# A change to a kernel

A Trainium2 kernel in raw Bass. Each change is traced through the code before it is run; then its result is given, and at the end why.

## The inputs

From the reference program:

~~~python
kernel_name = 'mk_early_fusion_d1_tok_img1024_r4_4a8fe6'
~~~

The reference program's inputs, by name, type and shape:

~~~text
x: float32 [16, 3, 96, 96]
txt: float32 [16, 32, 256]
L0_tok_W: float32 [768, 256]
L0_tok_b: float32 [256]
L0_tok_cls_token: float32 [1, 1, 256]
L0_tok_pos_embedding: float32 [1, 37, 256]
L0_tok_gamma: float32 [256]
L0_tok_beta: float32 [256]
L0_attn_Wq: float32 [256, 256]
L0_attn_bq: float32 [256]
L0_attn_Wk: float32 [256, 256]
L0_attn_bk: float32 [256]
L0_attn_Wv: float32 [256, 256]
L0_attn_bv: float32 [256]
L0_attn_Wg: float32 [256, 256]
L0_attn_bg: float32 [256]
L0_attn_Wo: float32 [256, 256]
L0_attn_bo: float32 [256]
L0_attn_gamma: float32 [256]
L0_attn_beta: float32 [256]
L0_ffn_w1s: float32 [256, 1024]
L0_ffn_w2s: float32 [256, 1024]
L0_ffn_w3s: float32 [1024, 256]
L0_ffn_W1: float32 [8, 256, 1024]
L0_ffn_W2: float32 [8, 256, 1024]
L0_ffn_W3: float32 [8, 1024, 256]
L0_ffn_Wg: float32 [256, 8]
~~~

## The kernel

This version passes the check below. Parts that the changes do not touch are left out, as marked.

~~~python
from contextlib import ExitStack
import concourse.bass as bass
import numpy as np
from concourse import mybir
F32 = mybir.dt.float32
F32R = mybir.dt.float32r
I32 = mybir.dt.int32
ALU = mybir.AluOpType
ACT = mybir.ActivationFunctionType
AX = mybir.AxisListType
P = 128
EPS = 1e-5
# ... lines 13 to 18 left out
ROWS = 128
LATE = 2
RING = 3
# ... lines 22 to 33 left out
def constants(z):
    S = z["S"]
    n_thr = -(-z["T"] // ROWS)
    cols, parts = {}, []
    def put(name, a):
        full = np.zeros((P, a.shape[1]), np.float32)
        full[:a.shape[0]] = a
        at = sum(x.shape[1] for x in parts)
        cols[name] = (at, at + a.shape[1])
# ... lines 43 to 61 left out
def build(nc, a, out, z, cols):
    B, C, D, F, S, NC, NP, HP, HW, T = (z[k] for k in ("B", "C", "D", "F", "S", "NC", "NP", "HP", "HW", "T"))
    NG, SH, MAXR = z["NG"], z["SH_TILES"], z["MAX_ROUTED"]
# ... lines 65 to 69 left out
    HALF = F // 2
    FC = HALF // P
    WCOLS = KD * F
    E = E_ROUTED
    NTHR = cols["thr"][1] - cols["thr"][0]
    EARLY = SH - LATE
    AGAIN = E + 1
    xs = nc.dram_tensor("xs", ((SH + MAXR) * ROWS, D), F32, kind="Internal").ap()
    ys = nc.dram_tensor("ys", ((EARLY + MAXR) * ROWS, D), F32, kind="Internal").ap()
    hs = nc.dram_tensor("hs", (SH * ROWS, D), F32, kind="Internal").ap()
    row_d = nc.dram_tensor("row_d", (SH * ROWS, 1), I32, kind="Internal").ap()
    with ExitStack() as ctx:
        base = -(-nc.sbuf_base // 64) * 64
        part = 3 * WCOLS * 4
        slots = [[base + 2 * k * part, base + 2 * (k + 1) * part] for k in range(RING)]
        kept = [slots[-1][1], nc.sbuf_usable_end]
        def sb(name, shape, dt=F32, at=kept):
            size = -(-int(np.prod(shape[1:])) * 4 // 64) * 64
            assert at[0] + size <= at[1], f"no room for {name}: {at}"
            at[0] += size
            return nc.alloc_sbuf_tensor_at(name, shape, dt, offset=at[0] - size)
        def ps(name, shape):
            return ctx.enter_context(nc.psum_tensor(name, shape, F32))
        def sem(name):
            return ctx.enter_context(nc.semaphore(name))
        const = sb("const", [P, max(c[1] for c in cols.values())])
        w_parts = sb("w_parts", [P, RING, 2, 3 * WCOLS], F32R, at=[slots[0][0], slots[-1][1]])
        w_hi, w_lo = w_parts[:, :, 0, :], w_parts[:, :, 1, :]
        raw = [sb(f"raw{m}", [P, WCOLS]) for m in range(3)]
# ... lines 99 to 105 stand in the diff
            return const[0:n, lo:hi]
        rest = list(kept)
        early = [list(rest), slots[1], slots[0]]
        def front_sb(name, shape, dt=F32):
            size = -(-int(np.prod(shape[1:])) * 4 // 64) * 64
            at = next(x for x in early if x[0] + size <= x[1])
            return sb(name, shape, dt, at=at)
        def late_sb(name, shape, dt=F32):
            return sb(name, shape, dt, at=slots[2])
        eps = late_sb("eps", [P, 1])
        tick = late_sb("tick", [1, 5])
        img = sb("img", [QR, C, PATCH * HW], at=slots[0])
        img_p = sb("img_p", [QR, C, PATCH * HW], at=slots[0])
        pt = front_sb("pt", [P, KX, B * NP])
        w_tok = front_sb("w_tok", [P, KX, D])
        zero = front_sb("zero", [P, D])
        w_q, w_k, w_v, w_g, w_o = (front_sb(n, [P, KD, D]) for n in ("w_q", "w_k", "w_v", "w_g", "w_o"))
        w_r = late_sb("w_r", [P, KD, E])
        vec_rows = front_sb("vec_rows", [6 * KD, P])
        vec = late_sb("vec", [P, 6 * KD])
        row_bias = front_sb("row_bias", [NC, D])
        gam_b = front_sb("gam_b", [NC, D])
        bet_b = front_sb("bet_b", [NC, D])
        bv_b = front_sb("bv_b", [S, D])
        bo_b = late_sb("bo_b", [S, D])
        tokT_all = front_sb("tokT_all", [P, KD, B, NC])
        tokT = front_sb("tokT", [P, KD, GB, S])
        tok = front_sb("tok", [NC, GB, D])
        xn = front_sb("xn", [S, GB, D])
# ... lines 135 to 165 left out
        pos = late_sb("pos", [S, B, E])
        posm = late_sb("posm", [S, B, E])
        row_f = late_sb("row_f", [S, B])
        ord_c = late_sb("ord_c", [1, MAXR, E])
        tab_f = late_sb("tab_f", [1, ROWS_AT + MAXR])
        first = late_sb("first", [1, MAXR])
        second = late_sb("second", [1, MAXR])
        beyond = late_sb("beyond", [1, MAXR])
        back = late_sb("back", [1, 1])
        rear = list(rest)
        xr = sb("xr", [ROWS, D], at=rear)
        xT_hi = sb("xT_hi", [P, KD, ROWS], F32R, at=rear)
        xT_lo = sb("xT_lo", [P, KD, ROWS], F32R, at=rear)
        gl = sb("gl", [ROWS, 2, HALF], at=rear)
        hid = sb("hid", [ROWS, 2, HALF], at=rear)
        hT_hi = sb("hT_hi", [P, 2, FC, ROWS], F32R, at=rear)
        hT_lo = sb("hT_lo", [P, 2, FC, ROWS], F32R, at=rear)
        y_sb = sb("y_sb", [ROWS, D], at=rear)
        row_t = sb("row_t", [ROWS, SH], I32, at=rear)
        h_fl = sb("h_fl", [ROWS, SH, D], at=rear)
        tail = [base + (E - 1) % RING * 2 * part, base + ((E - 1) % RING + 1) * 2 * part]
        ysh = sb("ysh", [ROWS, EARLY, D], at=tail)
        yg = sb("yg", [ROWS, SH, D], at=tail)
        pS = ps("pS", [P, 4, 512])
        pT = ps("pT", [P, 2, 512])
        pV = ps("pV", [P, 2, 512])
        pU = [(pS[:, 0, :], pS[:, 1, :]), (pS[:, 2, :], pS[:, 3, :])]
        pH = [pT[:, 0, :], pT[:, 1, :]]
# ... lines 194 to 200 stand in the diff
            scattered wsp_hi wsp_hi3 wsp_lo12 wsp_lo3 xr_in xt xhi xlo u0 u1 g0 g1 hid0 hid1 tr0 tr1 hi0 hi1 lo0 lo1 count_ok
            y_mm y_ev y_st row_in h_in ysh_in gathered sum1 sum2 sum3 late_out gathered_late out_st""".split()
        s = {n: sem(n) for n in names}
        for n in lns:
            for k in ("st", "mv", "sd", "r", "nmr"):
                s[f"{n}_{k}"] = sem(f"{n}_{k}")
        x_in = a["x"]
        tokens = xs[0:T, :].rearrange("(b t) d -> t b d", t=S)
        block = ctx.enter_context(nc.Block())
        @block.sync
        def _(sp):
            sp.dma_start(const[:, :], a["const"]).then_inc(s["const_in"], 16)
            for r in range(HP):
                sp.dma_start(img[r * B:(r + 1) * B, :, :],
                             x_in[:, :, r * PATCH:(r + 1) * PATCH, :].rearrange("b c r w -> b c (r w)")).then_inc(s["img_in"], 16)
            for n, v in enumerate(("tok_b", "bq", "bk", "bg", "ga", "ba")):
                sp.dma_start(vec_rows[n * KD:(n + 1) * KD, :],
                             a[v].rearrange("(m p) -> m p", p=P)).then_inc(s["vecs_in"], 16)
            sp.dma_start(w_tok[:, :, :], a["tok_W"].rearrange("(k p) n -> p k n", p=P)).then_inc(s["rest_in"], 16)
            sp.dma_start(row_bias[:, :], a["pos"][0]).then_inc(s["rest_in"], 16)
            sp.dma_start(tok[0:1, 0, :], a["cls"][0]).then_inc(s["rest_in"], 16)
            sp.dma_start(gam_b[:, :], a["tg"].partition_broadcast(NC)).then_inc(s["rest_in"], 16)
            sp.dma_start(bet_b[:, :], a["tb"].partition_broadcast(NC)).then_inc(s["rest_in"], 16)
            sp.dma_start(bv_b[:, :], a["bv"].partition_broadcast(S)).then_inc(s["rest_in"], 16)
            sp.dma_start(bo_b[:, :], a["bo"].partition_broadcast(S)).then_inc(s["rest_in"], 16)
            sp.dma_start(h[NC:S, :, :], a["txt"].rearrange("b t d -> t b d")).then_inc(s["txt_in"], 16)
            for w, v in ((w_q, "Wq"), (w_k, "Wk"), (w_v, "Wv"), (w_g, "Wg"), (w_o, "Wo"), (w_r, "Wr")):
                sp.dma_start(w[:, :, :], a[v].rearrange("(k p) n -> p k n", p=P)).then_inc(s["attn_in"], 16)
# ... lines 229 to 234 stand in the diff
            full = SH - 1
# ... lines 236 to 261 stand in the diff
            sp.wait_ge(s["last_st"], 16)
            sp.dma_start(ysh[:, :, :], ys[0:EARLY * ROWS, :].rearrange("(c p) d -> p c d", p=ROWS)).then_inc(s["ysh_in"], 16)
            flat = out.rearrange("b t d -> (b t) d")
            def store(c):
                n = min(ROWS, T - c * ROWS)
                sp.dma_start(flat[c * ROWS:c * ROWS + n, :], h_fl[0:n, c, :]).then_inc(s["out_st"], 16)
            for j in range(LATE - 1):
                sp.wait_ge(s["late_out"], j + 1)
                store(EARLY + j)
            for c in range(EARLY):
                sp.wait_ge(s["sum2"], c + 1)
                store(c)
            sp.wait_ge(s["late_out"], LATE)
            store(SH - 1)
            sp.wait_ge(s["out_st"], 16 * SH)
# ... lines 277 to 290 stand in the diff
            n = MAXR - E
            pool.dma_start(ys[(EARLY + E) * ROWS:, :].rearrange("(c p) d -> p c d", p=P),
                           zero[:, :].unsqueeze(1).to_broadcast([P, n, D])).then_inc(s["zero_y"], 16)
            def residual_bias(g):
                pool.wait_ge(s["ht_ok"], g + 1)
                pool.wait_ge(s["h2_st"], 16 * g)
                pool.wait_ge(s["xn2_ok"], g)
                pool.tensor_tensor(h2[:, :, :], h[:, bass.ds(g * GB, GB), :],
                                   bo_b[:, :].unsqueeze(1).to_broadcast([S, GB, D]), ALU.add).then_inc(s["hb_ok"], 1)
            def lower(k, m, slot):
                pool.wait_ge(s["wsp_hi"], 2 * k + m + 1)
                w = slice(m * WCOLS, (m + 1) * WCOLS)
                lo, hi = w_lo[:, slot, w], w_hi[:, slot, w]
                if not isinstance(k, int):
                    lo, hi = (x.rearrange("p a n -> p (a n)") for x in (lo, hi))
                pool.tensor_tensor(lo, raw[m][:, :], hi.bitcast(F32), ALU.subtract).then_inc(s["wsp_lo12"], 1)
            def x4(g):
# ... lines 308 to 334 stand in the diff
                x4(i + 1)
                residual_bias(i)
            residual_bias(NG - 1)
            pool.wait_ge(s["rows_ok"], 1)
            pool.wait_ge(s["xn2_cp"], 16 * NG)
            pool.wait_ge(s["zero_out"], 32)
            for b in range(B):
                pool.indirect_dma_start(out=xs, out_offset=bass.IndirectOffsetOnAxis(ap=rows_sb[0:S, 0, b:b + 1], axis=0),
                                        in_=h[0:S, b, :], in_offset=None).then_inc(s["scattered"], 16)
            pool.dma_start(row_d[0:T, :].rearrange("(b t) o -> t (b o)", t=S), rows_sb[0:S, 1, :],
                           allow_slow_non_contiguous=True).then_inc(s["row_st"], 16)
            pool.wait_ge(s["row_st"], 16)
            full, rest_rows = T // ROWS, T % ROWS
            pool.dma_start(row_t[:, 0:full], row_d[0:full * ROWS, :].rearrange("(c p) o -> p (c o)", p=ROWS),
# ... lines 349 to 360 stand in the diff
                n = min(ROWS, T - c * ROWS)
                pool.indirect_dma_start(out=yg[0:n, c, :], out_offset=None, in_=ys,
                                        in_offset=bass.IndirectOffsetOnAxis(ap=row_t[0:n, c:c + 1], axis=0))\
                    .then_inc(s["gathered_late" if c >= EARLY else "gathered"], 16)
        @block.tensor
        def _(pe):
            ident = cst("ident")
            def mm(o, l, r, start, stop):
                return pe.matmul(o, l, r, start=start, stop=stop)
            banks = [pS[:, r, :] for r in range(4)] + [pT[:, 0, :], pT[:, 1, :], pV[:, 0, :], pV[:, 1, :]]
            def x1():
                for j in range(2 * KX):
                    pe.wait_ge(s["imgp_dve"], 1)
                    if j >= 2 * KX // C:
                        pe.wait_ge(s["imgp_act"], 1)
                    if j >= 4 * KX // C:
                        pe.wait_ge(s["imgp_dve"], 2)
                    if j >= 8:
                        pe.wait_ge(s["pt_act"] if j % 2 == 0 else s["pt_dve"], (j - 8) // 2 + 1)
                    k = j // 2
                    for q in range(HP // 2):
                        wp = j % 2 * (HP // 2) + q
                        at = wp * PATCH * PATCH + (k % 2) * P
                        last = pe.transpose(banks[j % 8][:, q * QR:(q + 1) * QR], img_p[:, k // 2, at:at + P],
                                            ident[0:QR, 0:QR])
                    last.then_inc(s["xtr"], 1)
            def x2(banks, batches, ks):
                b0, b1 = batches
                for k in ks:
# ... lines 390 to 396 left out
            def x3(g):
                if isinstance(g, int) and g == 0:
                    pe.wait_ge(s["emb0_act"], 1)
                    pe.wait_ge(s["emb0_dve"], 1)
# ... lines 401 to 413 left out
            def x6(g):
                pe.wait_ge(s["xn_ok"], g + 1)
                if not isinstance(g, int) or g > 1:
# ... lines 417 to 488 left out
            def y6_transpose(g, last=False):
                pe.wait_ge(s["xn2_ok"], g + 1)
                pe.wait_ge(s["v_ok"], min(g + 2, NG) if isinstance(g, int) else g + 2)
                if last:
                    pe.wait_ge(s["lg_ok"], g)
                elif isinstance(g, int) and g == NG - 2:
# ... lines 495 to 505 left out
            def x_transpose(t, bank):
                pe.wait_ge(s["xr_in"], 16 * t + 16)
                for m in range(KD):
                    last = pe.transpose(bank[:, m * ROWS:(m + 1) * ROWS], xr[:, m * P:(m + 1) * P], ident)
                last.then_inc(s["xt"], 1)
            def weights_ready(k):
                pe.wait_ge(s["wsp_hi"], 2 * k + 2)
                pe.wait_ge(s["wsp_lo12"], 2 * k + 2)
# ... lines 514 to 516 left out
            def up(hf, slot, name):
                for k in range(KD):
                    xh, xl = xT_hi[:, k, :], xT_lo[:, k, :]
                    for part, st, w in ((xh, True, w_hi), (xh, False, w_lo), (xl, False, w_hi)):
                        for j in range(2):
                            at = j * WCOLS + k * F + hf * HALF
                            last = mm(pU[hf][j], part, w[:, slot, at:at + HALF],
                                      k == 0 and st, k == KD - 1 and part is xl)
                last.then_inc(s[name], 1)
            pe.wait_ge(s["const_in"], 16)
            pe.wait_ge(s["vecs_in"], 96)
# ... lines 528 to 530 left out
            pe.wait_ge(s["rest_in"], 112)
# ... lines 532 to 538 left out
            pe.wait_ge(s["attn_in"], 96)
# ... lines 540 to 555 left out
            with pe.Fori(1, NG - 1) as i:
# ... lines 557 to 587 left out
            def slot(t, e, at, e1, at1, counting=False, ahead=True, final=False, late=0):
# ... lines 589 to 602 left out
                pe.wait_ge(s["wsp_lo3"], e1 + 1)
                if late:
                    pe.wait_ge(s["late_out"], late)
                else:
                    pe.wait_ge(s["y_ev"], t - 1)
# ... lines 608 to 615 left out
            slot(1, 0, 0, 0, 0, counting=True)
            with pe.Fori(2, EARLY) as t:
                slot(t, 0, 0, 0, 0)
            pe.wait_ge(s["tab_ok"], 1)
            nt = pe.value_load(tab[0:1, LAST:LAST + 1], min_val=EARLY + E - 1, max_val=EARLY + MAXR - 1) + 1
            with pe.Fori(EARLY, nt) as t:
                e1 = pe.value_load(tab[0:1, bass.ds(t - EARLY, 1)], min_val=0, max_val=E)
                e = pe.value_load(tab[0:1, bass.ds(t - EARLY + 1, 1)], min_val=1, max_val=E)
                slot(t, e, bass.ds(e % RING, 1), e1, bass.ds(e1 % RING, 1))
            slot(nt, AGAIN, AGAIN % RING, E, E % RING)
            for j in range(1, LATE):
                slot(nt + j, AGAIN, AGAIN % RING, AGAIN, AGAIN % RING, ahead=j < LATE - 1, late=j - 1)
            slot(nt + LATE, AGAIN, AGAIN % RING, AGAIN, AGAIN % RING, final=True, late=LATE - 1)
        @block.scalar
        def _(act):
            def deviation(name, n, g):
                l = lns[name]
                act.wait_ge(s[name + "_mv"], g + 1)
                act.activation(l["sd"][0:n, :], l["mv"][0:n, :, 1], ACT.Sqrt, bias=eps[0:n, :]).then_inc(s[name + "_sd"], 1)
            def norm(name, src, dst, done, n, g):
                l = lns[name]
                act.wait_ge(s[name + "_nmr"], g + 1)
                for b in range(GB):
                    last = act.activation(dst[:, b, :], src(b), ACT.Identity, bias=l["nmr"][0:n, b:b + 1],
                                          scale=l["r"][0:n, b:b + 1])
                last.then_inc(s[done], 1)
            def regroup(c):
                act.wait_ge(s["img_in"], 16 * HP)
                act.activation(img_p[:, c, :].rearrange("q (wp r v) -> q wp r v", r=PATCH, v=PATCH),
                           img[:, c, :].rearrange("q (r wp v) -> q wp r v", r=PATCH, v=PATCH), ACT.Copy).then_inc(s["imgp_act"], 1)
            def x1():
                for j in range(0, 2 * KX, 2):
                    act.wait_ge(s["xtr"], j + 1)
                    act.activation(pt[:, j // 2, 0:XH], ([pS[:, r, :] for r in range(4)] + [pT[:, 0, :], pT[:, 1, :],
                                   pV[:, 0, :], pV[:, 1, :]])[j % 8][:, 0:XH], ACT.Copy).then_inc(s["pt_act"], 1)
            def embedded(m, n_mm, src, batches, dst, done):
                b0, b1 = batches
                act.wait_ge(s["tokmm"], n_mm)
                act.activation(dst.rearrange("p b (hp wp) -> p wp hp b", wp=HP),
# ... lines 655 to 664 stand in the diff
                else:
                    hi = w_hi[:, bass.ds(k % RING, 1), w].rearrange("p a n -> p (a n)")
                act.activation(hi, raw[m][:, :], ACT.Copy).then_inc(s["wsp_hi"], 1)
            def x2(g):
                act.wait_ge(s["tok_t"], g)
                act.activation(tokT[:, :, :, 0:NC], tokT_all[:, :, bass.ds(g * GB, GB), :], ACT.Copy).then_inc(s["tokT_ok"], 1)
            def x4(g):
                norm("lt", lambda b: tok[:, b, :], tok, "tn_ok", NC, g)
            def x5(g):
                act.wait_ge(s["xn_t"], 2 * g)
                norm("lx", lambda b: h[:, bass.ds(g * GB + b, 1), :].rearrange("t b d -> t (b d)"), xn, "xn_ok", S, g)
            def x6(g):
                act.wait_ge(s["xn_t"], 2 * g + 1)
                act.wait_ge(s["g_mm"], 2 * g)
                act.activation(xnT[:, 0, :], pT[:, 0, 0:GS], ACT.Copy).then_inc(s["xnT_act"], 1)
            def x7_keys(g):
                act.wait_ge(s["sc"], 2 * GB * g)
                for m in range(KD):
                    act.wait_ge(s["k_mm"], 2 * g + m + 1)
                    last = act.activation(kT[:, m, :], pS[:, m, 0:GS], ACT.Identity, bias=vec[:, 2 * KD + m:2 * KD + m + 1])
                last.then_inc(s["k_ok"], 1)
            def x7_gate(g):
                act.wait_ge(s["u_ok"], g)
                for m in range(KD):
                    act.wait_ge(s["g_mm"], 2 * g + m + 1)
                    last = act.activation(gate[:, m, :], pS[:, 2 + m, 0:GS], ACT.Sigmoid,
                                          bias=vec[:, 3 * KD + m:3 * KD + m + 1])
                last.then_inc(s["g_ok"], 1)
# ... lines 693 to 712 left out
            def y5(g):
# ... lines 714 to 718 left out
                act.dma_start(hrows[:, bass.ds(g * GB, GB), :], h2[:, :, :]).then_inc(s["h2_st"], 16)
                act.wait_ge(s["xn2_ok"], g + 1)
                act.dma_start(tokens[:, bass.ds(g * GB, GB), :], xn2[:, :, :]).then_inc(s["xn2_st"], 16)
                act.dma_start(h[0:S, bass.ds(g * GB, GB), :], xn2[:, :, :]).then_inc(s["xn2_cp"], 16)
# ... lines 723 to 728 left out
            def y6_logits(g):
                act.wait_ge(s["lg_mm"], g + 1)
                act.activation(lg[:, bass.ds(g * GB, GB), :].rearrange("t b e -> t (b e)"), pT[0:S, 0, 0:GB * E],
                               ACT.Copy).then_inc(s["lg_ok"], 1)
            def load_rows(block):
                act.dma_start(xr[:, :], xs[bass.ds(block * ROWS, ROWS), :]).then_inc(s["xr_in"], 16)
            def x_hi(t, bank):
                act.wait_ge(s["xt"], t + 1)
# ... lines 737 to 741 left out
            act.wait_ge(s["eps_set"], 1)
# ... lines 743 to 746 left out
            act.wait_ge(s["col_set"], 1)
            embedded(0, 1, pV, (0, GB), tokT[:, 0, :, 1:NC], "emb0_act")
            split_hi(0, 0)
            split_hi(0, 1)
            act.wait_ge(s["txt_in"], 16)
# ... lines 752 to 789 left out
            with act.Fori(1, NG - 2) as i:
                step(i)
            step(NG - 2, last=True)
            act.wait_ge(s["zero_out"], 32)
            act.wait_ge(s["xn2_st"], 16)
            load_rows(0)
# ... lines 796 to 805 left out
            load_rows(1)
            y2_deviation(NG - 1)
            y3(NG - 1)
            gelu(0, 0)
            gelu(1, 0)
            deviation("l2", S, NG - 1)
            y5(NG - 1)
            x_hi(1, pX)
            act.wait_ge(s["xn2_st"], 16 * (NG - 1))
            load_rows(2)
            y6_transposed(NG - 1)
            y6_logits(NG - 1)
            assert 2 * ROWS <= GS and 3 * ROWS <= (NG - 1) * GS
            def slot(t, look=None, split=None, evacuate=True, ahead=True, final=False):
                act.wait_ge(s["tr0"], t)
                act.activation(hT_hi[:, 0, :, :].rearrange("p c n -> p (c n)"), pH[0], ACT.Copy).then_inc(s["hi0"], 1)
                if look:
                    look()
                if not final:
                    gelu(0, t)
                act.wait_ge(s["tr1"], t)
                act.wait_ge(s["y_mm"], t - 1)
                act.activation(hT_hi[:, 1, :, :].rearrange("p c n -> p (c n)"), pH[1], ACT.Copy).then_inc(s["hi1"], 1)
                if split:
                    split(0)
                if not final:
                    gelu(1, t)
                    if ahead:
                        x_hi(t + 1, pX)
                if split:
                    split(1)
                if evacuate:
                    act.wait_ge(s["y_mm"], t)
                    act.wait_ge(s["y_st"], 16 * (t - 1))
                    act.activation(y_sb[:, :], pY, ACT.Copy).then_inc(s["y_ev"], 1)
            slot(1, split=lambda m: split_hi(1, m))
            with act.Fori(2, EARLY - 1) as t:
                slot(t)
            act.wait_ge(s["scattered"], 16 * B)
            slot(EARLY - 1, split=lambda m: split_hi(2, m))
            act.wait_ge(s["tab_ok"], 1)
            nt = act.value_load(tab[0:1, LAST:LAST + 1], min_val=EARLY + E - 1, max_val=EARLY + MAXR - 1) + 1
            with act.Fori(EARLY, nt) as t:
                at = {}
                def look():
                    at["split"] = act.value_load(tab[0:1, bass.ds(t - EARLY + SPLIT12, 1)], min_val=0, max_val=AGAIN)
                def split_next(m):
                    with act.If(at["split"] > 0):
                        split_hi(at["split"], m)
                slot(t, look, split_next)
            slot(nt)
            for j in range(1, LATE):
                slot(nt + j, evacuate=False, ahead=j < LATE - 1)
            slot(nt + LATE, evacuate=False, final=True)
        @block.vector
        def _(dve):
            def sums(name, src, n, batches):
                for b in batches:
                    last = dve.bn_stats(lns[name]["st"][0:n, b, :], src(b))
                return last
            def stats(name, src, n, g, batches=range(GB)):
                l = lns[name]
                sums(name, src, n, batches).then_inc(s[name + "_st"], 1)
                dve.wait_ge(s[name + "_st"], g + 1)
                dve.memset(l["tick"][0:1, :], 0.0)
                for b in range(GB):
                    last = dve.bn_aggr(l["mv"][0:n, b, :], l["st"][0:n, b, :])
                last.then_inc(s[name + "_mv"], 1)
            def recip(name, n, g, with_mean=True):
                l = lns[name]
                dve.wait_ge(s[name + "_sd"], g + 1)
                dve.reciprocal(l["r"][0:n, :], l["sd"][0:n, :]).then_inc(s[name + "_r"], 1)
                if with_mean:
                    dve.wait_ge(s[name + "_r"], g + 1)
                    dve.scalar_tensor_tensor(out=l["nmr"][0:n, :], in0=l["mv"][0:n, :, 0], scalar=-1.0,
                                             in1=l["r"][0:n, :], op0=ALU.mult, op1=ALU.mult).then_inc(s[name + "_nmr"], 1)
            def regroup(c):
                dve.wait_ge(s["img_in"], 16 * HP)
                dve.tensor_copy(img_p[:, c, :].rearrange("q (wp r v) -> q wp r v", r=PATCH, v=PATCH),
                                img[:, c, :].rearrange("q (r wp v) -> q wp r v", r=PATCH, v=PATCH)).then_inc(s["imgp_dve"], 1)
            def x1():
                for j in range(1, 2 * KX, 2):
                    dve.wait_ge(s["xtr"], j + 1)
                    bank = (pS[:, j % 8, :] if j % 8 < 4 else (pT if j % 8 < 6 else pV)[:, j % 2, :])
                    dve.tensor_copy(pt[:, j // 2, XH:2 * XH], bank[:, 0:XH]).then_inc(s["pt_dve"], 1)
            def embedded(m, n_mm, src, batches, dst, done):
                b0, b1 = batches
                dve.wait_ge(s["tokmm"], n_mm)
                dve.tensor_scalar(dst.rearrange("p b (hp wp) -> p wp hp b", wp=HP),
                                  src[:, m, 0:(b1 - b0) * NP].rearrange("p (wp hp b) -> p wp hp b", hp=HP, b=b1 - b0),
                                  vec[:, m:m + 1], None, ALU.add).then_inc(s[done], 1)
            def split3(k):
                w3 = slice(2 * WCOLS, 3 * WCOLS)
                if isinstance(k, int):
# ... lines 900 to 909 stand in the diff
            def x_lo(t, bank):
                dve.wait_ge(s["xhi"], t + 1)
                dve.tensor_tensor(xT_lo[:, :, :].rearrange("p k n -> p (k n)"), bank,
                                  xT_hi[:, :, :].rearrange("p k n -> p (k n)").bitcast(F32), ALU.subtract).then_inc(s["xlo"], 1)
            def hidden(hf, t):
                dve.wait_ge(s[f"g{hf}"], t + 1)
                if not isinstance(t, int) or t > 0:
                    dve.wait_ge(s[f"tr{hf}"], t)
                dve.tensor_tensor(hid[:, hf, :], pU[hf][1], gl[:, hf, :], ALU.mult).then_inc(s[f"hid{hf}"], 1)
            def hidden_lo(hf, t):
                dve.wait_ge(s[f"hi{hf}"], t + 1)
                f = "p c n -> p (c n)"
                dve.tensor_tensor(hT_lo[:, hf, :, :].rearrange(f), pH[hf], hT_hi[:, hf, :, :].rearrange(f).bitcast(F32),
                                  ALU.subtract).then_inc(s[f"lo{hf}"], 1)
            def x3(g):
                dve.wait_ge(s["tok_t"], g + 1)
                dve.wait_ge(s["ht_ok"], g)
                dve.tensor_tensor(tok[:, :, :], pT[0:NC, :, :].rearrange("t a (b d) -> t (a b) d", d=D),
                                  row_bias[:, :].unsqueeze(1).to_broadcast([NC, GB, D]), ALU.add).then_inc(s["tok_ok"], 1)
            def x4a(g):
                dve.wait_ge(s["tok_ok"], g + 1)
                sums("lt", lambda b: tok[:, b, :], NC, range(GB // 2))
            def x4b(g):
                stats("lt", lambda b: tok[:, b, :], NC, g, range(GB // 2, GB))
            def x4c(g):
                recip("lt", NC, g)
            def x4d(g):
                dve.wait_ge(s["tn_ok"], g + 1)
                dve.tensor_tensor(tok[:, :, :], tok[:, :, :], gam_b[:, :].unsqueeze(1).to_broadcast([NC, GB, D]), ALU.mult)\
                    .then_inc(s["ht_c"], 1)
            def x5a(g):
                dve.wait_ge(s["ht_ok"], g + 1)
                dve.memset(tick[:, 1:2], 0.0)
                stats("lx", lambda b: h[:, bass.ds(g * GB + b, 1), :].rearrange("t b d -> t (b d)"), S, g)
# ... lines 944 to 949 left out
            def x7_queries(g):
                dve.wait_ge(s["sc"], 2 * GB * g)
                for m in range(KD):
                    dve.wait_ge(s["q_mm"], 2 * g + m + 1)
                    for o, which in enumerate(("even", "odd")):
                        last = dve.tensor_scalar(qq[:, m, :, o, :], pS[:, 2 + m, 0:GS].rearrange("p (b t) -> p b t", b=GB),
                                                 vec[:, KD + m:KD + m + 1], cst(which), ALU.add, ALU.mult)
                last.then_inc(s["q_ok"], 1)
            def x7_values(g):
                dve.wait_ge(s["v_mm"], g + 1)
                dve.wait_ge(s["pv"], GB * g)
                dve.tensor_tensor(vv[:, :, :], pT[0:S, :, :].rearrange("t a (b d) -> t (a b) d", d=D),
                                  bv_b[:, :].unsqueeze(1).to_broadcast([S, GB, D]), ALU.add).then_inc(s["v_ok"], 1)
# ... lines 963 to 972 left out
            def y1_gather(g, b):
                dve.wait_ge(s["re_ok"], GB * g + b + 1)
                odd = pV[:, b % 2, 0:4 * S].rearrange("p (m o t) -> p m o t", m=KD, o=2)[:, :, 1, :]
                dve.scalar_tensor_tensor(out=rT[:, :, b * S:(b + 1) * S], in0=odd, scalar=cst("odd"), in1=r_even[:, b % 2, :, :],
                                         op0=ALU.mult, op1=ALU.add).then_inc(s["rt_ok"], 1)
            def y2_center(g):
                dve.wait_ge(s["mean_mm"], g + 1)
                dve.scalar_tensor_tensor(out=rT[:, :, :], in0=pV[:, 0:1, 0:GS].to_broadcast([P, KD, GS]), scalar=-1.0 / D,
                                         in1=rT[:, :, :], op0=ALU.mult, op1=ALU.add).then_inc(s["cen_ok"], 1)
# ... lines 982 to 990 left out
            def y4(g):
                dve.wait_ge(s["o_mm"], g + 1)
                dve.wait_ge(s["hb_ok"], g + 1)
                dve.tensor_tensor(h2[:, :, :], pV[0:S, :, :].rearrange("t a (b d) -> t (a b) d", d=D), h2[:, :, :],
                                  ALU.add).then_inc(s["h2_ok"], 1)
# ... lines 996 to 1006 left out
            dve.wait_ge(s["rest_in"], 112)
            dve.tensor_tensor(row_bias[0:1, :], row_bias[0:1, :], tok[0:1, 0, :], ALU.add).then_inc(s["cls_ok"], 1)
# ... lines 1009 to 1012 left out
            dve.wait_ge(s["cls_ok"], 1)
            dve.wait_ge(s["col_set"], 1)
            embedded(1, 1, pV, (0, GB), tokT[:, 1, :, 1:NC], "emb0_dve")
# ... lines 1016 to 1021 left out
            dve.tensor_tensor(h[0:NC, 0:GB, :], tok[:, :, :], bet_b[:, :].unsqueeze(1).to_broadcast([NC, GB, D]), ALU.add)\
                .then_inc(s["ht_ok"], 1)
            embedded(1, 2, pS, (GB, B), tokT_all[:, 1, GB:B, 1:NC], "emb_dve")
            dve.wait_ge(s["txt_in"], 16)
# ... lines 1026 to 1061 left out
            with dve.Fori(1, NG - 1) as i:
# ... lines 1063 to 1071 left out
            split3(0)
# ... lines 1073 to 1095 left out
            then(dve.scalar_tensor_tensor(out=posm[:, :, :], in0=eq[:, :, :], scalar=-float(E),
                                          in1=cst("expert_late", S).unsqueeze(1).to_broadcast(be),
                                          op0=ALU.mult, op1=ALU.add))
# ... lines 1099 to 1109 left out
            def slot(t, between=None, look=None, ahead=True, final=False):
# ... lines 1111 to 1122 left out
            def places():
                fl = "t e b -> t (e b)"
                then(dve.tensor_tensor_scan(cin[:, :, :].rearrange(fl), cst("ones", S)[:, 0:B * E], tot[:, :, :].rearrange(fl),
                                            0.0, ALU.mult, ALU.add))
# ... lines 1127 to 1130 left out
                then(dve.tensor_reduce(tiles[:, :], over[:, :, :], AX.X, ALU.add))
                then(dve.tensor_tensor_scan(tin[:, :], cst("ones", S)[:, 0:E], tiles[:, :], 0.0, ALU.mult, ALU.add))
                then(dve.tensor_tensor(tex[:, :], tin[:, :], tiles[:, :], ALU.subtract))
            def rows_and_table():
                then(dve.scalar_tensor_tensor(out=delta[:, :], in0=tex[:, :], scalar=float(ROWS), in1=cex[:, :, 0],
                                              op0=ALU.mult, op1=ALU.subtract))
                then(dve.tensor_tensor(pos[:, :, :].rearrange("t b e -> t e b"), cex[:, :, :],
                                       delta[:, :].unsqueeze(2).to_broadcast([S, E, B]), ALU.add))
                then(dve.tensor_tensor(posm[:, :, :], pos[:, :, :], befo[:, :, :], ALU.add))
                then(dve.tensor_tensor(pos[:, :, :], posm[:, :, :], pick[:, :, :], ALU.mult))
                then(dve.tensor_reduce(row_f[:, :], pos[:, :, :], AX.X, ALU.add))
                dve.tensor_scalar(rows_sb[0:S, 0, :], row_f[:, :], float(SH * ROWS), None, ALU.add)
                dve.tensor_scalar(rows_sb[0:S, 1, :], row_f[:, :], float(EARLY * ROWS), None, ALU.add).then_inc(s["rows_ok"], 1)
# ... lines 1144 to 1147 left out
                then(dve.tensor_reduce(tab_f[0:1, 1:LAST], ord_c[:, :, :], AX.X, ALU.add))
                dve.tensor_scalar(tab_f[0:1, LAST:LAST + 1], n_tiles, float(EARLY - 1), None, ALU.add)
                experts = tab_f[0:1, 1:LAST]
                then(dve.tensor_tensor(first[:, :], experts, tab_f[0:1, 0:MAXR], ALU.subtract))
                dve.scalar_tensor_tensor(out=tab_f[0:1, SPLIT3:SPLIT3 + MAXR], in0=experts, scalar=1.0, in1=first[:, :],
                                         op0=ALU.add, op1=ALU.mult)
                then(dve.scalar_tensor_tensor(out=second[:, :], in0=experts, scalar=float(E), in1=first[:, :],
                                              op0=ALU.is_lt, op1=ALU.mult))
                dve.scalar_tensor_tensor(out=tab_f[0:1, SPLIT12:SPLIT12 + MAXR], in0=experts, scalar=2.0, in1=second[:, :],
                                         op0=ALU.add, op1=ALU.mult)
                dve.tensor_scalar(beyond[:, :], cst("tile", 1), 2.0, n_tiles, ALU.add, ALU.is_ge)
                then(dve.tensor_scalar(back[:, :], n_tiles, -1.0, float(EARLY - SH), ALU.mult, ALU.add))
                then(dve.scalar_tensor_tensor(out=beyond[:, :], in0=beyond[:, :], scalar=back[:, :], in1=cst("tile", 1),
                                              op0=ALU.mult, op1=ALU.add))
                then(dve.tensor_scalar(tab_f[0:1, ROWS_AT:ROWS_AT + MAXR], beyond[:, :], float(SH + 2), None, ALU.add))
                dve.tensor_copy(tab[0:1, :], tab_f[:, :]).then_inc(s["tab_ok"], 1)
# ... lines 1164 to 1166 left out
            slot(2, route)
            with dve.Fori(3, EARLY - 2) as t:
                slot(t)
            slot(EARLY - 2, lambda: split3(1))
            slot(EARLY - 1)
            dve.wait_ge(s["tab_ok"], 1)
            nt = dve.value_load(tab[0:1, LAST:LAST + 1], min_val=EARLY + E - 1, max_val=EARLY + MAXR - 1) + 1
            with dve.Fori(EARLY, nt) as t:
                at = {}
                def look():
                    at["split"] = dve.value_load(tab[0:1, bass.ds(t - EARLY + SPLIT3, 1)], min_val=0, max_val=AGAIN)
                def split_next():
                    with dve.If(at["split"] > 0):
                        split3(at["split"])
                slot(t, split_next, look)
            def rows(c):
                return min(ROWS, T - c * ROWS)
            def residual_and_shared():
                dve.wait_ge(s["h_in"], 32)
                dve.wait_ge(s["ysh_in"], 16)
                for c in range(EARLY):
                    dve.tensor_tensor(ysh[:, c, :], ysh[:, c, :], h_fl[:, c, :], ALU.add).then_inc(s["sum1"], 1)
            def residual_and_routed():
                dve.wait_ge(s["gathered_late"], 16 * LATE)
                for c in range(EARLY, SH):
                    dve.tensor_tensor(yg[0:rows(c), c, :], yg[0:rows(c), c, :], h_fl[0:rows(c), c, :], ALU.add)\
                        .then_inc(s["sum3"], 1)
            def late_out(j):
# ... lines 1195 to 1197 left out
                dve.tensor_tensor(h_fl[0:rows(c), c, :], pY[0:rows(c), :], yg[0:rows(c), c, :], ALU.add)\
                    .then_inc(s["late_out"], 1)
            slot(nt)
            for j in range(1, LATE):
                slot(nt + j, residual_and_shared if j == LATE - 1 else None, ahead=j < LATE - 1)
# ... lines 1203 to 1205 left out
            slot(nt + LATE, final=True)
            dve.wait_ge(s["gathered"], 16 * EARLY)
            dve.wait_ge(s["sum1"], EARLY)
            for c in range(EARLY):
                dve.tensor_tensor(h_fl[:, c, :], ysh[:, c, :], yg[:, c, :], ALU.add).then_inc(s["sum2"], 1)
            late_out(LATE - 1)
INS = {"x": "x", "txt": "txt", "tok_W": "L0_tok_W", "tok_b": "L0_tok_b", "cls": "L0_tok_cls_token",
# ... lines 1213 to 1215 left out
       "w1s": "L0_ffn_w1s", "w2s": "L0_ffn_w2s", "w3s": "L0_ffn_w3s", "W1": "L0_ffn_W1", "W2": "L0_ffn_W2",
       "W3": "L0_ffn_W3", "Wr": "L0_ffn_Wg"}
def kernel(**inputs):
# ... lines 1219 to 1222 left out
    B, C, H, _ = arrays["x"].shape
    z = shapes_of(B, C, H, arrays["txt"].shape[1], arrays["txt"].shape[2], arrays["w1s"].shape[1])
    arrays["const"], cols = constants(z)
    aps = {n: nc.dram_tensor("in_" + n, v.shape, F32, kind="ExternalInput").ap() for n, v in arrays.items()}
# ... lines 1227 to 1230 left out
~~~

## The check

Each version is built for the chip and then run in the instruction-level simulator with its race detector on. The run must end, and the outputs must be finite and agree with the reference within bounds. A version can fail by a data race, a semaphore race, a deadlock, NaN or inf, wrong values, a read of memory that it has not written, or a refusal by the build. The simulator fills memory that was never written with NaN and refuses most reads of bytes that still belong to an earlier tile.

## Change 1, to the kernel above

~~~diff
--- before.py
+++ after.py
@@ -99,7 +99,6 @@
         rows_sb = sb("rows_sb", [P, 2, B], I32)
         LAST, SPLIT3, SPLIT12, ROWS_AT = MAXR + 1, MAXR + 2, 2 * MAXR + 2, 3 * MAXR + 2
         tab = sb("tab", [P, ROWS_AT + MAXR], I32)
-        load_tick = sb("load_tick", [1, 4, RING])
         h = sb("h", [S, B, D], at=slots[2])
         def cst(name, n=P):
             lo, hi = cols[name]
@@ -194,7 +193,7 @@
         pY, pX = pV[:, 0, 0:D], pV[:, 1, 0:KD * ROWS]
         pX0 = pS[:, 2, 0:KD * ROWS]
         pC = pT[0:S, 1, :]
-        names = """zero_y last_st cls_ok emb0_act emb0_dve const_in attn_in vecs_in txt_in img_in rest_in w0_in w1_in w2_in next_w0_in next_w1_in next_w2_in eps_set col_set zero_set ticks_set zero_out
+        names = """zero_y last_st cls_ok emb0_act emb0_dve const_in attn_in vecs_in txt_in img_in rest_in w0_in w1_in w2_in eps_set col_set zero_set zero_out
             vec_t vec_ok xtr pt_act pt_dve tokmm tokT_ok imgp_act imgp_dve emb_act emb_dve tok_t tok_ok tn_ok ht_c ht_ok xn_ok xn_t xnT_act xnT_dve
             q_mm k_mm v_mm g_mm q_ok k_ok v_ok g_ok sc p_ok pv re_ok rt_ok mean_mm cen_ok sq_ok var_mm sdT_ok rinv_ok zn_ok z_ok u_ok o_mm hb_ok h2_ok xn2_ok
             h2_st xn2_st xn2_cp x2_t x2T_ok lg_mm lg_ok pick_ok count_mm route rows_ok tab_ok row_st
@@ -229,6 +228,24 @@
             for m, v in enumerate(("w1s", "w2s", "w3s")):
                 sp.dma_start(raw[m][:, :].rearrange("p (k n) -> p k n", k=a[v].shape[0] // P),
                              a[v].rearrange("(k p) n -> p k n", p=P)).then_inc(s[f"w{m}_in"], 16)
+            def load_weights(k, m, again=False):
+                if m < 2:
+                    sp.wait_ge(s["wsp_lo12"], 2 * k - 1 + m)
+                else:
+                    sp.wait_ge(s["wsp_lo3"], k)
+                if again:
+                    v = a[("w1s", "w2s", "w3s")[m]].rearrange("(k p) n -> p k n", p=P)
+                else:
+                    v = a[("W1", "W2", "W3")[m]][bass.ds(k - 1, 1)].rearrange("e (k p) n -> p (e k) n", p=P)
+                sp.dma_start(raw[m][:, :].rearrange("p (k n) -> p k n", k=v.shape[1]), v).then_inc(s[f"w{m}_in"], 16)
+            def load_rows(t, block):
+                sp.wait_ge(s["xt"], t)
+                sp.dma_start(xr[:, :], xs[bass.ds(block * ROWS, ROWS), :]).then_inc(s["xr_in"], 16)
+            def store_tile(t, done="y_st"):
+                sp.wait_ge(s["y_ev"], t + 1)
+                sp.dma_start(ys[bass.ds(t * ROWS, ROWS), :], y_sb[:, :]).then_inc(s[done], 16)
+            for m in range(3):
+                load_weights(1, m)
             sp.wait_ge(s["zero_out"], 32)
             sp.wait_ge(s["zero_y"], 16)
             sp.wait_ge(s["h2_st"], 16 * NG)
@@ -236,26 +253,39 @@
             last = T - full * ROWS
             sp.dma_start(h_fl[:, 0:full, :], hs[0:full * ROWS, :].rearrange("(c p) d -> p c d", p=ROWS)).then_inc(s["h_in"], 16)
             sp.dma_start(h_fl[0:last, full, :], hs[full * ROWS:T, :]).then_inc(s["h_in"], 16)
-            def load_rows(t, block):
-                sp.wait_ge(s["xt"], t)
-                sp.dma_start(xr[:, :], xs[bass.ds(block * ROWS, ROWS), :]).then_inc(s["xr_in"], 16)
-            def store_tile(t, done="y_st"):
-                sp.wait_ge(s["y_ev"], t + 1)
-                sp.dma_start(ys[bass.ds(t * ROWS, ROWS), :], y_sb[:, :]).then_inc(s[done], 16)
             sp.wait_ge(s["xn2_st"], 16 * NG)
-            with sp.Fori(1, EARLY - 2) as t:
+            load_rows(3, 3)
+            store_tile(0)
+            load_weights(2, 0)
+            load_weights(2, 1)
+            with sp.Fori(2, EARLY - 2) as t:
                 load_rows(t + 2, t + 2)
                 store_tile(t - 1)
             sp.wait_ge(s["scattered"], 16 * B)
-            for t in (EARLY - 2, EARLY - 1):
-                load_rows(t + 2, SH + t + 2 - EARLY)
-                store_tile(t - 1)
+            load_rows(EARLY, SH)
+            store_tile(EARLY - 3)
+            load_weights(2, 2)
+            load_rows(EARLY + 1, SH + 1)
+            store_tile(EARLY - 2)
+            load_weights(3, 0)
+            load_weights(3, 1)
             sp.wait_ge(s["tab_ok"], 1)
             nt = sp.value_load(tab[0:1, LAST:LAST + 1], min_val=EARLY + E - 1, max_val=EARLY + MAXR - 1) + 1
             with sp.Fori(EARLY, nt) as t:
                 block = sp.value_load(tab[0:1, bass.ds(t - EARLY + ROWS_AT, 1)], min_val=EARLY, max_val=SH + MAXR - 1)
                 load_rows(t + 2, block)
+                split12 = sp.value_load(tab[0:1, bass.ds(t - EARLY + SPLIT12, 1)], min_val=0, max_val=AGAIN)
+                split3 = sp.value_load(tab[0:1, bass.ds(t - EARLY + SPLIT3, 1)], min_val=0, max_val=AGAIN)
                 store_tile(t - 1)
+                for split, ms in ((split3, (2,)), (split12, (0, 1))):
+                    with sp.If(split > 0):
+                        with sp.If(split < E):
+                            k = nc.s_assert_within(split, 1, E - 1, skip_runtime_bounds_check_because="the two Ifs")
+                            for m in ms:
+                                load_weights(k + 1, m)
+                        with sp.If(split == E):
+                            for m in ms:
+                                load_weights(AGAIN, m, again=True)
             store_tile(nt - 1, "last_st")
             for j in range(2, LATE):
                 load_rows(nt + j, EARLY + j)
@@ -277,14 +307,12 @@
         @block.gpsimd
         def _(pool):
             pool.memset(zero[:, :], 0.0).then_inc(s["zero_set"], 1)
-            pool.memset(load_tick[:, :, :], 0.0).then_inc(s["ticks_set"], 1)
             pool.memset(eps[:, :], EPS).then_inc(s["eps_set"], 1)
             pool.memset(tokT_all[:, :, :, 0:1], 0.0)
             pool.memset(tokT[:, :, :, :], 0.0).then_inc(s["col_set"], 1)
             pool.wait_ge(s["rest_in"], 112)
             pool.wait_ge(s["txt_in"], 16)
             pool.wait_ge(s["zero_set"], 1)
-            pool.wait_ge(s["ticks_set"], 1)
             pool.dma_start(xs[SH * ROWS:, :].rearrange("(c p) d -> p c d", p=P),
                            zero[:, :].unsqueeze(1).to_broadcast([P, MAXR, D])).then_inc(s["zero_out"], 16)
             pool.dma_start(xs[T:SH * ROWS, :], zero[0:SH * ROWS - T, :]).then_inc(s["zero_out"], 16)
@@ -308,27 +336,8 @@
                 pool.wait_ge(s["ht_c"], g + 1)
                 pool.tensor_tensor(h[0:NC, bass.ds(g * GB, GB), :], tok[:, :, :],
                                    bet_b[:, :].unsqueeze(1).to_broadcast([NC, GB, D]), ALU.add).then_inc(s["ht_ok"], 1)
-            def load_weights(k, m):
-                if m < 2:
-                    pool.wait_ge(s["wsp_lo12"], 2 * k - 1 + m)
-                else:
-                    pool.wait_ge(s["wsp_lo3"], k)
-                at = bass.ds(k % RING, 1)
-                pool.tensor_tensor(load_tick[:, m, at], load_tick[:, 3, at], load_tick[:, 3, at], ALU.add)
-                if isinstance(k, int) and k == AGAIN:
-                    v = a[("w1s", "w2s", "w3s")[m]].rearrange("(k p) n -> p k n", p=P)
-                else:
-                    v = a[("W1", "W2", "W3")[m]][bass.ds(k - 1, 1)].rearrange("e (k p) n -> p (e k) n", p=P)
-                pool.dma_start(raw[m][:, :].rearrange("p (k n) -> p k n", k=v.shape[1]), v).then_inc(s[f"next_w{m}_in"], 16)
-            def next_weights(k, slot):
-                for m in range(2):
-                    lower(k, m, slot)
-                    load_weights(k + 1, m)
-                load_weights(k, 2)
             lower(0, 0, 0)
             lower(0, 1, 0)
-            load_weights(1, 0)
-            load_weights(1, 1)
             x4(1)
             residual_bias(0)
             with pool.Fori(1, NG - 1) as i:
@@ -349,12 +358,9 @@
                            allow_slow_non_contiguous=True)\
                 .then_inc(s["row_in"], 16)
             pool.dma_start(row_t[0:rest_rows, full:full + 1], row_d[full * ROWS:T, :]).then_inc(s["row_in"], 16)
-            with pool.Fori(1, E) as k:
-                next_weights(k, bass.ds(k % RING, 1))
-            next_weights(E, E % RING)
-            lower(AGAIN, 0, AGAIN % RING)
-            lower(AGAIN, 1, AGAIN % RING)
-            load_weights(AGAIN, 2)
+            with pool.Fori(1, AGAIN + 1) as k:
+                lower(k, 0, bass.ds(k % RING, 1))
+                lower(k, 1, bass.ds(k % RING, 1))
             pool.wait_ge(s["row_in"], 32)
             pool.wait_ge(s["last_st"], 16)
             for c in list(range(EARLY, SH)) + list(range(EARLY)):
@@ -655,10 +661,7 @@
                                src[:, m, 0:(b1 - b0) * NP].rearrange("p (wp hp b) -> p wp hp b", hp=HP, b=b1 - b0),
                                ACT.Identity, bias=vec[:, m:m + 1]).then_inc(s[done], 1)
             def split_hi(k, m):
-                if isinstance(k, int) and k == 0:
-                    act.wait_ge(s[f"w{m}_in"], 16)
-                else:
-                    act.wait_ge(s[f"next_w{m}_in"], 16 * k)
+                act.wait_ge(s[f"w{m}_in"], 16 * k + 16)
                 w = slice(m * WCOLS, (m + 1) * WCOLS)
                 if isinstance(k, int):
                     hi = w_hi[:, k % RING, w]
@@ -900,10 +903,7 @@
                     lo, hi = w_lo[:, k % RING, w3], w_hi[:, k % RING, w3]
                 else:
                     lo, hi = (w[:, bass.ds(k % RING, 1), w3].rearrange("p a n -> p (a n)") for w in (w_lo, w_hi))
-                if isinstance(k, int) and k == 0:
-                    dve.wait_ge(s["w2_in"], 16)
-                else:
-                    dve.wait_ge(s["next_w2_in"], 16 * k)
+                dve.wait_ge(s["w2_in"], 16 * k + 16)
                 dve.tensor_copy(hi, raw[2][:, :]).then_inc(s["wsp_hi3"], 1)
                 dve.wait_ge(s["wsp_hi3"], k + 1)
                 dve.tensor_tensor(lo, raw[2][:, :], hi.bitcast(F32), ALU.subtract).then_inc(s["wsp_lo3"], 1)
~~~

### Trace

**Step 1. Hunks in order.**
- Hunk 1: the buffer `load_tick` leaves `kept`.
- Hunk 2: the names `next_w0_in`..`next_w2_in` and `ticks_set` leave the semaphore list.
- Hunk 3: SP gains `load_weights`, earlier definitions of `load_rows` and `store_tile`, and three loads for k=1 before its `zero_out` wait.
- Hunk 4: SP's tile loop is peeled at t=1 and at its end. Loads for k=2 and 3 are placed between, and two table reads with `If`s enter the runtime loop.
- Hunks 5 to 7: Pool loses its memset, its tick wait and all weight loads. Only `lower(k, 0/1)` for k=1..AGAIN remains.
- Hunks 8 and 9: `split_hi` and `split3` wait `w{m}_in >= 16*k+16`.

**Step 2. Removed names.** `load_tick` was written by the memset and by the tick `tensor_tensor`; both are gone. `ticks_set` had one increment and one wait, both gone. `next_w*_in` was waited in `split_hi` and `split3`, both rewritten. Later `kept` buffers move down 64 bytes, so space only grows. `rest = list(kept)` and `rear` move together. In the printed lines nothing dangles.

**Step 3. Do the counts of `w{m}_in` match?** Load 0 gives 16 and load k gives 16k+16, provided every k is loaded exactly once and in order. For m=0,1 the static loads are 0, 1, 2, 3. In the runtime loop, `SPLIT12` is `(experts+2)*second`, nonzero on the first tile of expert e<E, so its values are 3..E+1. Values 3..E-1 load 4..E, value E loads AGAIN, and E+1 falls through both `If`s. For m=2 the static loads are 0, 1, 2. `SPLIT3` is `(experts+1)*first`, values 2..E+1, which loads 3..E, then AGAIN, then nothing. `min_val=EARLY+E-1` on the last tile agrees with at least one tile per expert. Every index is loaded once, so the counts match.

**Step 4. Can one count be met by two loads in flight?** Load k of m=0 waits `wsp_lo12 >= 2*k-1`. That is `lower(k-1,0)`, which waited `wsp_hi >= 2*(k-1)+1`, which followed act's wait for 16k on `w0_in`. So load k-1 has fully landed before load k is issued, and two DMAs never share the count. For m=1 the threshold is 2k, met by `lower(k-1,1)`. For m=2 it is `wsp_lo3 >= k`, met by `split3(k-1)`. The same chains cover the overwrite of `raw[m]`: both readers of the old bytes, the hi copy and the subtraction, have completed. All increments now come from SP, so there is no mixed queue either.

**Step 5. Does SP block too early at k=1?** `load_weights(1,2)` waits `wsp_lo3 >= 1`, from `split3(0)` on DVE after its group loop. Everything that loop and `split3(0)` take from SP (`attn_in`, `txt_in`, `rest_in` and `w2_in` among them) was issued earlier. Tiles 0 to 2 are fetched by act with its own `load_rows`. The h rows come from act's DMAs. SP's next work, the `h_fl` load and tile 3, is not an input to the group loop. No cycle is visible.

**Step 6. Does SP block too early at k=2?** The order is `load_rows(3,3)`, `store_tile(0)`, `load_weights(2,0)`, `load_weights(2,1)`, then row load 4. The weight load waits `wsp_lo12 >= 3`, `lower(1,0)` on Pool. Pool reaches it only after `rows_ok`, `xn2_cp`, `zero_out` and `row_st`. Could `rows_ok` need tile 4 or a store after tile 0? It comes from DVE's routing, passed as `slot(2, route)`; later slots before `EARLY-2` carry no routing. Slot 2 looks ahead to tile 3, already issued. Act's slot 2 evacuation waits `y_st >= 16`, which is `store_tile(0)`, already issued. PE slot 2 waits `y_ev >= 1` and `wsp_lo3 >= 1`. The bodies of the DVE slot and of route are left out, but the printed call places it no later than slot 2. `lower(1,*)` also needs `wsp_hi >= 3` and 4, from act's `slot(1)`, whose `split_hi(1,m)` needs 32 on `w0_in`/`w1_in`, issued in step 5. SP is released while the others stand at slot 3 at worst.

**Step 7. The peeled tiles.** The first Fori now runs t=2..EARLY-3, loading rows 4..EARLY-1 and storing 1..EARLY-4. Then come rows (EARLY, block SH), store EARLY-3, rows (EARLY+1, SH+1), store EARLY-2. The old text gave the same blocks, so no tile is lost or doubled. `load_weights(2,2)` waits `wsp_lo3 >= 2`, `split3(1)` in DVE slot EARLY-2. That slot looks ahead to row tile EARLY-1, already issued, and needs `w2_in >= 32`, issued at k=1. `load_weights(3,0)` and `(3,1)` wait 5 and 6, from `lower(2,*)` after act's `slot(EARLY-1)`. That slot needs 48 on `w0_in`/`w1_in` (issued), row tile EARLY (issued), `scattered` (Pool issued those before its loop) and, for evacuation, `y_st >= 16*(EARLY-2)`, stores 0..EARLY-3, all issued.

**Step 8. A runtime trip.** At t, SP issues rows t+2 (wait `xt >= t+2`, transposed in slot t) and store t-1 (wait `y_ev >= t`, act's slot t). Then `load_weights(split3+1,2)` waits for `split3` of this same slot, whose input was loaded one expert earlier. `load_weights(split12+1, 0/1)` waits `lower(split12,*)`, released by act's `split(0)` and `split(1)`, both before that slot's evacuation. Slot t+1 needs row t+2 and store t-1, both already issued. On the last trips, AGAIN for m=0,1 waits 2E+1 and 2E+2, met by `lower(E,*)`; AGAIN for m=2 waits E+1, met by `split3(E)`. Pool's loop ends at k=AGAIN, giving 2E+4 in all, enough for `weights_ready(AGAIN)`.

**Step 9. Does Pool now run ahead without its load waits?** `lower(k,m)` writes `w_lo` in slot k%3, last read by the up products of expert k-3. Act's `split_hi(k,0)` overwrites `w_hi` of that slot after `gelu(0,t)` in slot t, hence after PE finished all of expert k-3's ups; matmuls complete in program order. `lower` waits on that `wsp_hi`. For k=2 the late buffers and `h` lie in slot 2, and act waited `scattered` first. For k=1 Pool still has `rows_ok` in front. The lost waits ordered nothing else printed. The final gathers into `yg` keep `last_st`, and slot (E-1)%3 receives no AGAIN weights, since AGAIN%3 differs.

**Step 10. Legality.** SP DMAs are plain F32, DRAM to SBUF, with a register offset on the DRAM side, as its `xs` read has; no cast, so HWDGE allows them. The ranges are sound: k in 1..E-1, index k within W1's E entries. SP reads `tab` after `tab_ok`. The offsets of the two new reads reach at most 3*MAXR+1, below `ROWS_AT+MAXR`. `sp.If(split == E)` and `nc.s_assert_within` depend on builder behaviour that the printed code does not exercise; the Trainium skill does not say.

**Step 11. Weighing.** The riskiest new access is SP's overwrite of `raw[m]`, closed by `sp.wait_ge(s["wsp_lo12"], 2 * k - 1 + m)` and `sp.wait_ge(s["wsp_lo3"], k)`. The riskiest wait is k=2 before row tile 4, closed by `slot(2, route)` and the preceding `store_tile(0)`. A deadlock through unseen slot lines ranks first among the remaining risks, a builder refusal second. The forecast is a pass.

Verdict before the run: it passes the check (chance of passing: 82 in 100).

### Result

The version failed with a data race.

~~~text
RaceCondition: Single-core race (core 0)
WRITE(y_sb_144) without proper synchronization with prior op READ(zero_63) that updates zero_y to 16, but this WRITE only waited on zero_y >= 0. The prior op is SDMA packets on SWDGE queue 0 (qPoolDynamic) engines 0,1,2,3,4,5,6,7,8,9,10,11,12,13,14,15 (#2 on engine 0).
Prior Instruction I-422 :  PL DMACopy out=[dt.float32@ys_set+491520:[[256, 128], [32768, 8], [1, 256]]] in=[dt.float32@zero_63_set:[[256, 128], [0, 8], [1, 256]]] queue=qPoolDynamic mode=Copy oob_is_err=True cce_op=AluOpType.bypass single_packet=False ant_dge_precooked=False  update:S[zero_y]+=16
Current Instruction I-2347 : ACT Activation wait:S[y_st]>=0 out=[dt.float32@y_sb_144_set:[[256, 128], [1, 256]]] in=[dt.float32@pV_set:[[1024, 128], [1, 256]], 0, 1, 0] func=ActivationFunctionType.Copy  update:S[y_ev]++1
~~~

## Trying a fix

The message pairs the current ACT copy into `y_sb`, I-2347, with the earlier Pool DMA I-422, which reads `zero` and raises `zero_y` to 16. ACT waited only for `zero_y >= 0`; its `y_st >= 0` is slot 1's `16 * (t - 1)`. The two buffers share bytes. Formerly `split_hi(1, m)` waited for 16 on `next_w0_in` and `next_w1_in`, raised by Pool DMAs issued after I-422 on its queue; a later packet's write follows an earlier packet's read on each ring. Moving `load_weights(1, m)` to SP removed that order, and ACT's `zero_out >= 32` excludes I-422. ACT must wait for `zero_y >= 16`. Before `load_rows(0)` is the best place: every `rear` buffer's first write, by any engine, depends on or follows that load. SP's existing wait precedes only its own later work and what waits for that work, which ACT's first `y_sb` write does not.

~~~diff
--- before.py
+++ after.py
@@ -795,4 +795,5 @@
             step(NG - 2, last=True)
             act.wait_ge(s["zero_out"], 32)
+            act.wait_ge(s["zero_y"], 16)
             act.wait_ge(s["xn2_st"], 16)
             load_rows(0)
~~~

The full count of 16 means that every packet of I-422 has finished reading `zero`, and ACT's program order carries this to `y_sb`. Pool issues the DMA before its group work, so the wait should close no cycle; no space or other count changes. The chief risk is a second order lost with Pool's weight loads. For `split3(1)`, SP's wait for `lower(1,0)` before row tile 4 restores Pool's `xn2_cp` order. Left-out slot lines keep some doubt, but a pass is likely. Chance of passing: 84 in 100.

The patched version passed the check.

The pass confirms that ACT's `zero_y` wait supplies the missing order; it cures the fault, though the patched version was not run on a chip. The wait stands earlier than `y_sb` alone needs: it gives up any overlap of the `zero_y` DMA with ACT's `load_rows(0)` and the work behind it. Directly before `slot(1, ...)` is another place. The forecast's account of `split3(1)` rests partly on left-out slot lines.

## Why change 1 failed

The race detector's message shows the rule at work: another engine's overwrite of a DMA's source needs a wait, direct or through other engines, that covers the DMA's read. Before the change a wait on a later DMA of Pool's queue did so, because within each ring a later packet's write comes after an earlier packet's read. Nothing orders SP's DMAs after Pool's that way.

On a chip the order is missing too, but harm is unclear: the group loop gives the DMA much time, and damaged rows of `ys` would lie beyond the first EARLY+E tiles, where a gather might never read (not run).

The trace in hindsight. The forecast was wrong. Step 9 closed the matter too early with "The lost waits ordered nothing else printed". It looked at Pool's own lost load waits, against the weight slots and the final gathers; no step asked what the `next_w*_in` waits on ACT and DVE had also covered. Step 11 then named SP's overwrite of `raw[m]` as the riskiest new access and ranked only a deadlock and a builder refusal among the remaining risks, with no data race. Step 2 is true in saying "In the printed lines nothing dangles", but it checked names, not the order that their waits gave. It was assumed that a wait orders only its own DMA's bytes.

No step visited `pool.dma_start(ys[(EARLY + E) * ROWS:, :]...` with source `zero`, nor asked what `y_sb` overlays. The code prints `zero = front_sb(...)`, `rear = list(rest)` and `y_sb = sb(..., at=rear)`. The only printed wait on `zero_y` was SP's, and step 1 had noted that the loads for k=1 now stand ahead of SP's `zero_out` wait, which comes just before it. Following ACT back from its first `y_sb` write would have found no printed wait that covers this DMA. The counts in steps 3, 4, 7 and 8 hold on recount.

To carry over. When DMAs move from one queue to another, list the earlier DMAs of the old queue whose reads a wait on the moved ones also covered. For each buffer laid over their sources, find another wait, direct or through other engines, before the first overwrite.
